# A change to a kernel

A Trainium2 kernel in raw Bass. Each change is traced through the code before it is run; then its result is given, and at the end why.

## The inputs

From the reference program:

~~~python
kernel_name = 'mk_seq_preln_d2_jaxref_r8_2044e9'
~~~

The reference program's inputs, by name, type and shape:

~~~text
L0_attn_hidden_states: float32 [8, 256, 128]
L0_attn_W_qkv: float32 [2048, 128]
L0_attn_conv_w: float32 [2048, 1, 4]
L0_attn_W_z: float32 [1024, 128]
L0_attn_W_b: float32 [16, 128]
L0_attn_W_a: float32 [16, 128]
L0_attn_dt_bias: float32 [16]
L0_attn_A_log: float32 [16]
L0_attn_norm_weight: float32 [64]
L0_attn_W_out: float32 [128, 1024]
L0_ffn_gate_w: float32 [8, 128]
L0_ffn_gate_b: float32 [8]
L0_ffn_w1: float32 [8, 128, 176]
L0_ffn_b1: float32 [8, 176]
L0_ffn_w3: float32 [8, 128, 176]
L0_ffn_b3: float32 [8, 176]
L0_ffn_w2: float32 [8, 176, 128]
L0_ffn_b2: float32 [8, 128]
L0_ffn_sw1: float32 [128, 176]
L0_ffn_sb1: float32 [176]
L0_ffn_sw3: float32 [128, 176]
L0_ffn_sb3: float32 [176]
L0_ffn_sw2: float32 [176, 128]
L0_ffn_sb2: float32 [128]
L1_attn_ln1_g: float32 [128]
L1_attn_ln1_b: float32 [128]
L1_attn_ln2_g: float32 [128]
L1_attn_ln2_b: float32 [128]
L1_attn_Wqkv: float32 [128, 384]
L1_attn_Wo: float32 [128, 128]
L1_attn_W1: float32 [128, 512]
L1_attn_b1: float32 [512]
L1_attn_W2: float32 [512, 128]
L1_attn_b2: float32 [128]
L1_ffn_shared_up: float32 [1, 128, 512]
L1_ffn_shared_down: float32 [1, 512, 128]
L1_ffn_routed_up: float32 [8, 128, 512]
L1_ffn_routed_down: float32 [8, 512, 128]
L1_ffn_router_w: float32 [128, 8]
~~~

## The kernel

This version passes the check below. Parts that the changes do not touch are left out, as marked.

~~~python
from contextlib import ExitStack
import numpy as np
import concourse.bass as bass
from concourse import mybir
F32 = mybir.dt.float32
BF16 = mybir.dt.bfloat16
ALU = mybir.AluOpType
ACT = mybir.ActivationFunctionType
X_AXIS = mybir.AxisListType.X
XY_AXIS = mybir.AxisListType.XY
P = 128
SEQS, SEQ = 8, 256
CH = SEQ // P
PAIRS, G = SEQS // 2, 2 * CH
KH, VH, DH = 8, 16, 64
QK_TILES, V_TILES = 4, 8
MIX = 2 * QK_TILES + V_TILES
NP = MIX // 2
TAPS = 4
BATCH = 4
NB = VH // BATCH
BLOCK = 32
QUADS = P // BLOCK
HEADS = CH * VH
# ... lines 25 to 27 left out
UP0 = 14
AH, AD, AP = 16, 8, 32
AG = 4
HT1 = 4
NEG = -1e30
C_ID, C_UPTO, C_BEYOND = 0, 128, 256
# ... lines 34 to 40 left out
NORMS = ((0, G), (0, CH), (0, CH), (CH, G), (CH, G), (0, G), (0, G))
# ... lines 42 to 51 left out
PROJ_UP, PROJ_DOWN = (1, 2, 3, 5), 6
MLP_DOWN = 5
LEVEL32 = (7, 5)
# ... lines 55 to 64 stand in the diff
ARENA = 44032
AT_MIX, AT_REST = 11520, 13568
AT_PAIR = AT_MIX + UP0 * P
def constants():
# ... lines 69 to 77 left out
    for j in range(CH):
        for q, scale in enumerate((AD ** -0.5, 1.0)):
            at = (j * 2 + q) * AD
# ... lines 81 to 88 left out
        self.engine, self.sem, self.seq, self.per_seq, self.n = engine, sem, seq, per_seq, 0
# ... lines 90 to 95 left out
def program(nc, t, out):
    with ExitStack() as ctx:
# ... lines 98 to 102 left out
        ident, upto, beyond = con[:, C_ID:C_ID + P], con[:, C_UPTO:C_UPTO + P], con[:, C_BEYOND:C_BEYOND + P]
# ... lines 104 to 107 left out
        w_ba = sb("w_ba", [P, 2 * VH])
# ... lines 109 to 128 left out
        h_tok = sb("h_tok", [P, G, P])
# ... lines 130 to 135 left out
        def carve(phase, shape, at=None):
            n = int(np.prod(shape))
            if at is None:
                at = taken[phase]
# ... lines 140 to 146 left out
        at = carve(1, [HEADS, P])
# ... lines 148 to 167 left out
        mix_qk = [carve(1, [2 * QK_TILES, SEQ])]
        mix_v = carve(1, [V_TILES, SEQ])
        hT3 = carve(1, [3, SEQ])
        dm = [carve(1, [HEADS, P])]
# ... lines 172 to 180 left out
        log_decay = [sb(f"log_decay{r}", [P, CH, VH]) for r in range(2)]
        log_beta = [sb(f"log_beta{r}", [P, CH, VH]) for r in range(2)]
        ends = [sb(f"ends{r}", [P, 2, VH]) for r in range(2)]
# ... lines 184 to 186 left out
        k_tok = carve(1, [QK_TILES, P])
        v_tok = carve(1, [CH, VH, DH])
# ... lines 189 to 193 left out
        gm = [inv[:, 16 * r:16 * (r + 1), :].rearrange("p i j -> p (i j)") for r in range(2)]
# ... lines 195 to 197 left out
        hzT = w_eps[:, :, :].rearrange("p (m a) d -> p m (a d)", a=2)
# ... lines 199 to 238 left out
        ps = ctx.enter_context(nc.psum_tensor("ps", [P, 8, 512], F32))
# ... lines 240 to 259 left out
        def after(engine, name, count):
            if count > 0:
                engine.wait_ge(s[name], count)
        def stages(it):
            return 0 <= it < SEQS, 0 <= it + 1 < SEQS, 0 <= it + 2 < SEQS
        def squared(i):
            return dm[i % 2][:, 0:VH // 2, :].rearrange("p h (a d) -> p (h a) d", d=DH)
# ... lines 267 to 273 stand in the diff
            return ap.unsqueeze(1).to_broadcast([ap.shape[0], n, ap.shape[1]])
        def over_last(ap, n):
# ... lines 276 to 289 stand in the diff
            sp.dma_start(x_ln[:, :, :], tokens(t["x"], 0)).then_inc(s["ln_loaded"], 16)
            sp.dma_start(w_ba[:, :], t["w_ba"]).then_inc(s["w_a_in"], 16)
            sp.dma_start(w_mix, t["w_mix"]).then_inc(s["w_a_in"], 16)
# ... lines 293 to 295 left out
            for it in range(-2, SEQS):
# ... lines 297 to 304 left out
                if has_i:
                    sp.wait_ge(s["x_updated"], CH * (it + 1))
# ... lines 307 to 309 left out
                if it + 2 == SEQS - 1:
                    sp.wait_ge(s["mix_psum"], NP * SEQS)
                    sp.dma_start(w1, t["w1"]).then_inc(s["w1_in"], 16)
# ... lines 313 to 335 left out
        def _(pool):
            for dst, name in ((w3[:, :], "w3"), (b1[:, :], "b1"), (b3[:, :], "b3"),
                              (w2[:, :, :], "w2"), (gate_w[:, :], "gate_w")):
                pool.dma_start(dst, t[name]).then_inc(s["w_b_in"], 16)
            pool.dma_start(gate_b[:, :], t["gate_b"].partition_broadcast(P)).then_inc(s["w_b_in"], 16)
# ... lines 341 to 344 left out
            pool.dma_start(w2r[0:H1R, 0:E:2, :], t["w2r"][0:H1R, 0:E // 2, :]).then_inc(s["w_b_in"], 16)
            pool.dma_start(w2r[DH:DH + H1R, 1:E:2, :], t["w2r"][DH:DH + H1R, 0:E // 2, :]).then_inc(s["w_b_in"], 16)
            pool.dma_start(w2r[0:H1R, E, :], t["w2r"][0:H1R, E // 2, :]).then_inc(s["w_b_in"], 16)
            pool.dma_start(b2[0:E + 1, :], t["b2"]).then_inc(s["w_b_in"], 16)
# ... lines 349 to 363 left out
            def masked_decays(n, k):
                c, b = k // NB, k % NB
                if k == 0:
                    pool.wait_ge(s["logdec_ready"], n + 1)
                    after(pool, "uc_ready", n)
                if k == 2:
# ... lines 370 to 377 stand in the diff
                hs = slice(BATCH * b, BATCH * (b + 1))
                pool.tensor_tensor(w_eps[:, hs, :], eps[:, hs, :], over_last(ends[i % 2][:, 1, hs], DH), ALU.mult)\
                    .then_inc(s["we_ready"], 1)
# ... lines 381 to 383 left out
            def inverse_root(i, k):
                lo, hi = NORMS[k]
                pool.wait_ge(s["ln_var"], i * N_LN + k + 1)
                pool.tensor_tensor(rstd[:, lo:hi], var_eps[:, lo:hi], half_power[:, lo:hi], ALU.pow)\
# ... lines 388 to 409 left out
            def pair_layers(it, more):
# ... lines 411 to 419 left out
                pool.tensor_tensor(x2[:, :, :], x2[:, :, :], h_tok[:, :, :], ALU.add).then_inc(s["h_pool"], 1)
# ... lines 421 to 428 left out
        def _(act):
# ... lines 430 to 441 left out
            act.wait_ge(s["alog_split"], 2)
            act.activation(exp_a[:, :, :], exp_a[:, :, :], ACT.Exp).then_inc(s["setup_act"], 1)
            act.wait_ge(s["setup_pool"], 3)
# ... lines 445 to 451 stand in the diff
                act.activation(exp_out[:, :, :], exp_in[:, :, :], ACT.Exp).then_inc(s["exp_done"], 1)
            def decay_matrix(n, k):
                c, b = k // NB, k % NB
                if b == 0:
                    after(act, "o_psum", 4 * (n - 2) + 2 * (c + 1))
# ... lines 457 to 471 stand in the diff
                if p == 0:
                    after(act, "qs_psum", 2 * (f - 1))
                if p == QK_TILES:
                    after(act, "vtok_psum", 4 * f)
                for j in range(2):
                    m = 2 * p + j
                    act.activation(conv_tile(f, m), ps[:, PAIR_BANK[p], j * SEQ:(j + 1) * SEQ], ACT.Copy,
                                   scale=conv_w[:, m, TAPS - 1:TAPS]).then_inc(s["seeded"], 1)
            def silu(f, p):
                act.wait_ge(s["conv_done"], NP * f + p + 1)
                if p < QK_TILES:
                    both = mix_qk[f % 2][:, 2 * p:2 * p + 2, :]
                else:
                    both = mix_v[:, 2 * p - 2 * QK_TILES:2 * p - 2 * QK_TILES + 2, :]
                act.activation(both, both, ACT.Silu).then_inc(s["qk_silu" if p < QK_TILES else "v_silu"], 1)
# ... lines 487 to 498 stand in the diff
                act.wait_ge(s["at_ready"], CH * NB * n + NB * (c + 1))
                after(act, "b32_psum", 2 * n)
                after(act, "um_blocks", QUADS * n)
                for q in range(QUADS):
                    r = slice(BLOCK * q, BLOCK * (q + 1))
                    act.activation(atc[r, hs, :], at[r, hs, r], ACT.Copy).then_inc(s["atc_ready"], 1)
            def solved32(n, c):
                act.wait_ge(s["a32_psum"], 2 * n + c + 1)
                after(act, "b32_psum", 2 * n)
                act.wait_ge(s["sum_psum"], CH * NB * (n + 1))
# ... lines 509 to 514 left out
            def unit_blocks(n, q):
# ... lines 516 to 518 left out
                act.activation(um[r, :, r], uc[r, :, :], ACT.Copy, scale=-1.0).then_inc(s["um_blocks"], 1)
            def merged32(n, c):
# ... lines 521 to 527 left out
                act.activation(um[0:32, hs, 32:64], src[0:32], ACT.Copy, scale=-1.0).then_inc(s["u32_ready"], 1)
# ... lines 529 to 534 left out
            def merged64(n, c, g):
                hs = slice(VH * c + 8 * g, VH * c + 8 * (g + 1))
                act.wait_ge(s["b64_psum"], 4 * n + 2 * c + g + 1)
                act.activation(um[0:64, hs, 64:128], ps[0:64, MERGE64[2 * c + g], :].rearrange("p (h d) -> p h d", d=DH), ACT.Copy)\
                    .then_inc(s["u64_ready"], 1)
            def solutions(i, c):
                if c == 0:
                    after(act, "o_psum", 4 * i)
                else:
                    act.wait_ge(s["o_psum"], 4 * i + 2)
                    act.wait_ge(s["we_ready"], NB * (i + 1))
# ... lines 546 to 555 left out
            def end_state(i):
                act.wait_ge(s["s_psum"], i + 1)
                after(act, "qs_psum", 2 * i)
                act.activation(state[:, :, :], ps[:, 6, :].rearrange("p (a b) -> p a b", b=P), ACT.Copy)\
                    .then_inc(s["s_ready"], 1)
            def squares(i, c):
                act.wait_ge(s["hz_ready"], 4 * i + 2 * (c + 1))
                after(act, "o_var", CH * i + c)
                act.activation(squared(i), hz_slot(i, c), ACT.Square).then_inc(s["hz_sq"], 1)
            def turned_heads(i, c, j):
                act.wait_ge(s["hzT_psum"], 4 * i + 2 * c + j + 1)
                if c == 0:
# ... lines 568 to 574 stand in the diff
                act.activation(hT0, ps[:, FIRST_TURN[i > 0], :], ACT.Copy).then_inc(s["hT_ready"], 1)
            def gate_of_tile(p, k):
                act.wait_ge(s["up_psum"], p * UP0 + k + 1)
                act.activation(gate3[k % 3], ps[:, up_bank(p, k) + 1, :], ACT.Identity, bias=b3[:, UP_ORDER[k]:UP_ORDER[k] + 1])\
                    .then_inc(s["gate_done"], 1)
            def hidden_tiles_of(p, k):
                act.wait_ge(s["prod_ready"], p * UP0 + k + 1)
                act.activation(hid0[:, UP_ORDER[k] - 1:UP_ORDER[k] + 1, :], prod[prod_of(p, k)], ACT.Silu)\
                    .then_inc(s["hid_ready"], 1)
            def router(p, k):
                act.wait_ge(s["shift_ready"], p * N_RT + k + 1)
                act.activation(rexp[:, :, :], logit[:, :, :], ACT.Exp).then_inc(s["rexp_done"], 1)
            for it in range(-2, SEQS):
# ... lines 588 to 661 left out
                if it == SEQS - 2:
                    turned_first(0)
                    act.wait_ge(s["w_b_in"], 16 * 10)
# ... lines 665 to 716 left out
            def pair_layers(it, more):
                def transpose_out(k, gb=None):
                    act.wait_ge(s["hT_psum"], it * N_HT + k + 1)
                    src = ps[:, 7, :]
                    if gb is None:
                        act.activation(hT_m, src, ACT.Copy).then_inc(s["hT_ready"], 1)
                    else:
                        act.activation(hT, src, ACT.Identity, bias=ln_gb[:, 2 * gb + 1:2 * gb + 2],
                                       scale=ln_gb[:, 2 * gb:2 * gb + 1]).then_inc(s["hT_ready"], 1)
# ... lines 726 to 760 left out
                def probabilities(u):
                    if u >= 2:
                        act.wait_ge(s["av_psum"], it * UNITS + u - 1)
                    for j in range(4):
                        act.wait_ge(s["st_psum"], (it * UNITS + u) * 4 + j + 1)
                        act.activation(probsT[u % 2][:, j, :], ps[:, 4 + j, :], ACT.Exp).then_inc(s["probs_ready"], 1)
# ... lines 767 to 777 left out
                act.activation(a_outT, ps[:, 4, :], ACT.Copy).then_inc(s["aoT_ready"], 1)
# ... lines 779 to 797 left out
        def _(pe):
# ... lines 799 to 803 left out
            for bank in LEVEL32:
                for h in range(BATCH):
                    pe.transpose(ps[:, bank, h * P:(h + 1) * P], ident, ident)
# ... lines 807 to 821 stand in the diff
                if has_f:
# ... lines 823 to 831 stand in the diff
                    pe.wait_ge(s["z_done"], 4 * n + j + 1)
                elif has_i:
                    pe.wait_ge(s["hz_ready"], 4 * i + 3 + j)
                pe.matmul(ps[:, (7, 5)[j], :], hT3[:, n % 3, c * P:(c + 1) * P], w_z[:, 512 * j:512 * (j + 1)],
                          start=True, stop=True).then_inc(s["z_psum"], 1)
            def project(f, p, n, has_n):
                if p >= 5:
                    pe.wait_ge(s["conv_done"], NP * f + p - 1)
                elif not has_n:
                    pe.wait_ge(s["exp_in_ready"], f + 1)
                elif p < 2:
                    pe.wait_ge(s["dm_ready"], CH * NB * n + p + 7)
                elif p == 2:
                    pe.wait_ge(s["pt_ready"], CH * NB * (n + 1))
                else:
                    pe.wait_ge(s["vtok_ready"], 4 * (n + 1))
                for j in range(2):
                    m = 2 * p + j
                    mm = pe.matmul(ps[:, PAIR_BANK[p], j * SEQ:(j + 1) * SEQ], w_mix[:, m * P:(m + 1) * P], hT3[:, f % 3, :],
                                   start=True, stop=True)
                mm.then_inc(s["mix_psum"], 1)
            def decay_sums(n, k):
                if k < 2:
                    pe.wait_ge(s["conv_done"], NP * n + k + 1)
                else:
                    pe.wait_ge(s["dm_ready"], CH * NB * n + k - 1)
                pe.matmul(ps[:, k % 2, :].rearrange("p (h n) -> p h n", h=BATCH), causal_bf[:, 0, :],
                          over_heads(ident_bf[:, :], BATCH), start=True, stop=False, skip_group_check=True)
                pe.wait_ge(s["gm_ready"], CH * NB * n + k + 1)
                pe.matmul(ps[:, k % 2, :], beyond, gm[k % NB], start=False, stop=True, skip_group_check=True)\
                    .then_inc(s["sum_psum"], 1)
            def key_products(n, k):
                c, b = k // NB, k % NB
# ... lines 865 to 879 stand in the diff
                if c == 0 and j == 0:
                    pe.wait_ge(s["v_silu"], (NP - QK_TILES) * (n + 1))
                    pe.wait_ge(s["gam_ready"], n + 1)
                    if has_f:
                        pe.wait_ge(s["exp_in_ready"], f + 1)
                elif c == 0:
                    pe.wait_ge(s["pt_ready"], CH * NB * (n + 1))
                elif j == 0:
                    pe.wait_ge(s["ktok_ready"], n + 1)
# ... lines 889 to 900 stand in the diff
                    pe.wait_ge(s["tt_ready"], n + 1)
                pe.wait_ge(s["z_done"], 4 * n + 3 + c)
                for h in range(VH):
                    v = VH * c + h
                    o = slice(BLOCK * h, BLOCK * (h + 1))
                    pe.matmul(ps[32:64, LEVEL32[c], o], at[0:32, v, 32:64], tt[0:32, v, 0:32], start=True, stop=True)
                    mm = pe.matmul(ps[96:128, LEVEL32[c], o], at[64:96, v, 96:128], tt[64:96, v, 0:32], start=True, stop=True)
# ... lines 908 to 927 left out
            def solve64(i, n, g, has_i):
                if g == 0 and has_i:
                    pe.wait_ge(s["x_updated"], CH * i + 1)
# ... lines 931 to 943 left out
            def merge64(n, g):
                pe.wait_ge(s["x64_ready"], 4 * n + 4)
                if g == 1:
                    pe.wait_ge(s["u64_ready"], 4 * n + 1)
                for h in range(8):
                    mm = merge_head64(n, 1, g, h)
                mm.then_inc(s["b64_psum"], 1)
            def solve(i, c, g):
# ... lines 952 to 960 stand in the diff
                        pe.wait_ge(s["qs_done"], 2 * i + 1)
                for h in range(8):
                    v = 8 * g + h
                    mm = pe.matmul(ps[:, 5 + g, h * DH:(h + 1) * DH], um[:, VH * c + v, :], v_tok[:, c, v, :],
# ... lines 965 to 977 left out
            def end_state(i):
                pe.wait_ge(s["ktok_ready"], i + 1)
                pe.wait_ge(s["we_ready"], NB * (i + 1))
# ... lines 981 to 986 left out
            def from_state(i, first, banks, frees, done):
                for free, count in frees:
                    pe.wait_ge(s[free], count)
                for m in range(QK_TILES):
                    for g in range(2):
                        r = DH * g
                        mm = pe.matmul(ps[:, banks[g], m * P:(m + 1) * P], mix_qk[i % 2][r:r + DH, first + m, P:2 * P],
# ... lines 994 to 1015 stand in the diff
                pe.wait_ge(s["hzT_ready"], 4 * i + 2 * (c + 1))
                if c == 1 and has_n:
                    pe.wait_ge(s["u64_ready"], 4 * (i + 2))
                if c == 1:
                    pe.wait_ge(s["hz_ready"], 4 * i + 3)
                for m in range(V_TILES):
                    mm = pe.matmul(ps[:, 6 + c, 0:P], hzT[:, m, :], w_out[:, m, :], start=(m == 0), stop=(m == V_TILES - 1))
                mm.then_inc(s["y_psum"], 1)
            def turn_first(i):
                pe.wait_ge(s["h_ready"], i * N_LN + 1)
                if i == 0:
                    pe.wait_ge(s["dm_ready"], CH * NB * SEQS)
                for c in range(G):
                    mm = pe.transpose(ps[:, FIRST_TURN[i > 0], c * P:(c + 1) * P], h_tok[:, c, :], ident)
                mm.then_inc(s["hT_psum"], 1)
            def route_first(p):
                pe.wait_ge(s["w_b_in"], 16 * 10)
# ... lines 1033 to 1040 stand in the diff
                mm.then_inc(s["lg_psum"], 1)
            def up_tile(p, k):
                if p == 0 and k >= 2:
                    pe.wait_ge(s["prod_ready"], k - 1)
                elif p > 0 and k >= 3:
                    pe.wait_ge(s["prod_ready"], p * UP0 + k - 2)
# ... lines 1047 to 1052 left out
            for it in range(-2, SEQS):
# ... lines 1054 to 1068 left out
                if has_n:
                    decay_sums(n, 7)
                    key_products(n, 6)
# ... lines 1072 to 1082 stand in the diff
                    v_tokens(n, f, 0, 1, has_f)
                if has_i:
                    outputs(i, 0, 0)
# ... lines 1086 to 1091 stand in the diff
                if has_i:
                    pe.wait_ge(s["s_ready"], i + 1)
                    from_state(i, QK_TILES, (7, 5), (("hz_ready", 4 * i + 1), ("hz_ready", 4 * i + 2)), "ks_psum")
# ... lines 1095 to 1097 left out
                if has_f:
                    project(f, 1, n, has_n)
# ... lines 1100 to 1107 left out
                if has_f:
                    project(f, 2, n, has_n)
# ... lines 1110 to 1112 left out
                if has_f:
                    project(f, 3, n, has_n)
                if has_i:
                    outputs(i, 1, 1)
# ... lines 1117 to 1127 stand in the diff
                    project_out(i, n, 0, has_n)
                if has_n:
                    for c in range(CH):
# ... lines 1131 to 1140 left out
                if has_f:
                    decay_sums(f, 0)
                    project(f, 5, n, has_n)
# ... lines 1144 to 1150 stand in the diff
                    project(f, 6, n, has_n)
# ... lines 1152 to 1157 stand in the diff
                if has_n:
                    merge64(n, 0)
                if it == SEQS - 2:
# ... lines 1161 to 1169 left out
                    key_products(f, 2)
                    decay_sums(f, 3)
                if it == SEQS - 1:
# ... lines 1173 to 1180 stand in the diff
                    up_tile(0, 12)
            project_out(SEQS - 1, SEQS, 1, False)
            up_tile(0, 13)
            def pair_layers(it, more):
                def turn_tokens(k, src, ln):
                    pe.wait_ge(s["h_ready"], it * N_LN + ln + 1)
                    for c in range(G):
                        mm = pe.transpose(ps[:, 7, c * P:(c + 1) * P], src[:, c, :], ident)
                    mm.then_inc(s["hT_psum"], 1)
                    pe.wait_ge(s["hT_ready"], it * N_HT + k + 1)
# ... lines 1191 to 1194 left out
                if it > 0:
                    route_first(it)
                    for k in range(UP0):
                        up_tile(it, k)
                else:
                    pe.wait_ge(s["x_updated"], CH * SEQS)
                pe.wait_ge(s["rw_ready"], it * N_RT + 1)
# ... lines 1202 to 1208 stand in the diff
                        pe.wait_ge(s["merged"], it * G + 1)
                    for e in range(E):
                        if c == 0 and e % 2 == 0:
                            pe.wait_ge(s["hid_ready"], it * UP0 // 2 + 3 + e // 2)
                        o = ps[:, DOWN0[c] + e % 2, (e // 2) * P:(e // 2 + 1) * P]
                        pe.matmul(o, hid0[:, e, cs], w2[:, e, :], start=True, stop=False)
                        pe.matmul(o, hid0[:, E + e // 2, cs], w2r[:, e, :], start=False, stop=True)
                    if c == 0:
                        pe.wait_ge(s["hid_ready"], (it + 1) * UP0 // 2)
# ... lines 1218 to 1223 left out
                    pe.matmul(o, rwT[:, cs], b2[:, :], start=False, stop=True).then_inc(s["down_psum"], 1)
# ... lines 1225 to 1416 left out
        def _(dve):
            dve.wait_ge(s["consts_in"], 16)
            dve.tensor_copy(ident_bf[:, :], ident).then_inc(s["setup_dve"], 1)
            dve.tensor_copy(causal_bf[:, :, :], over_heads(con[:, C_CAUSAL:C_CAUSAL + P], AG)).then_inc(s["setup_dve"], 1)
# ... lines 1421 to 1428 left out
            def norm_before(me, src, chunks, prefix):
                lo, hi = chunks
# ... lines 1431 to 1437 left out
                dve.tensor_scalar(var_eps[:, lo:hi], mv[:, lo:hi, 1], 1e-5, None, ALU.add).then_inc(s[prefix + "ln_var"], 1)
            def norm_after(me, src, dst, chunks, prefix, count):
                dve.wait_ge(s[prefix + "ln_rstd"], count)
                for c in range(*chunks):
                    ins = dve.tensor_scalar(dst[:, c, :], src[:, c, :], mv[:, c, 0:1], rstd[:, c:c + 1],
# ... lines 1443 to 1445 left out
                ins.then_inc(s[prefix + "h_ready"], 1)
# ... lines 1447 to 1453 left out
            def convolve(me, f, p):
                dve.wait_ge(s["seeded"], f * MIX + 2 * p + 2)
                for sh in range(1, TAPS):
                    if sh > 1:
                        me.settle()
                    for j in range(2):
                        m = 2 * p + j
                        ins = dve.scalar_tensor_tensor(
                            conv_tile(f, m)[:, sh:SEQ], ps[:, PAIR_BANK[p], j * SEQ:(j + 1) * SEQ - sh],
                            conv_w[:, m, TAPS - 1 - sh:TAPS - sh], conv_tile(f, m)[:, sh:SEQ], ALU.mult, ALU.add)
                        if sh < TAPS - 1:
                            me.did(ins)
                ins.then_inc(s["conv_done"], 1)
# ... lines 1467 to 1473 stand in the diff
                dve.scalar_tensor_tensor(exp_in[:, :, :], pre[:, :, :], -1.0, pre[:, :, :], ALU.mult, ALU.min)\
                    .then_inc(s["exp_in_ready"], 1)
            def log_decays(me, i, part):
                u = exp_out[:, :, :]
                ld = log_decay[i % 2][:, :, :]
# ... lines 1479 to 1493 left out
                if part == 2:
# ... lines 1495 to 1500 left out
                    after(dve, "gm_ready", CH * NB * (i - 1))
                    after(dve, "gam_psum", i - 1)
                    after(dve, "dm_ready", CH * NB * (i - 1))
                    me.did(dve.tensor_scalar(log_beta[i % 2][:, :, :], sp_p[:, :, 0:VH], -1.0, None, ALU.mult))
                    me.did(dve.tensor_tensor(ld, sp_p[:, :, VH:2 * VH], over_heads(exp_a[:, 0, :], CH), ALU.mult))
                    me.settle()
                    me.did(dve.tensor_scalar(ld, ld, 1e4, -1.0, ALU.min, ALU.mult))
                    me.settle()
                    me.did(dve.tensor_tensor(ld, ld, over_heads(exp_a[:, 1, :], CH), ALU.mult))
# ... lines 1510 to 1523 stand in the diff
                if first == 0:
                    dve.wait_ge(s["atc_ready"], 2 * QUADS * (n + 1))
                    assert me.n == 0
                    me.did(dve.transpose(inv, atc[:, :, :].rearrange("p b i -> p i b")))
                for j in range(max(first, 1), last):
# ... lines 1529 to 1531 left out
                    me.did(dve.tensor_tensor(tmp, inv[:, j + 1:BLOCK, j:j + 1].to_broadcast([P, rows, j]),
# ... lines 1533 to 1558 left out
            def sum_squares(me, i, c):
# ... lines 1560 to 1562 left out
                dve.tensor_scalar(ssq[:, :], ssq[:, :], 1.0 / DH, 1e-6, ALU.mult, ALU.add).then_inc(s["o_var"], 1)
# ... lines 1564 to 1567 left out
            def residual(i, c):
# ... lines 1569 to 1572 left out
                dve.tensor_tensor(x_res[:, c, :], ps[:, 6 + c, 0:P], x_in[:, c, :], ALU.add)\
                    .then_inc(s["x_updated"], 1)
# ... lines 1575 to 1596 left out
            def route(me, it, k, with_bias):
# ... lines 1598 to 1636 left out
                dve.tensor_tensor(chosen_weights, score[:, :, :], is2[:, :, :], ALU.mult).then_inc(s["rw_ready"], 1)
            def product_of_tile(p, k):
                dve.wait_ge(s["gate_done"], p * UP0 + k + 1)
                if k % 2 == 0 and k >= (4 if p > 0 else 2):
                    dve.wait_ge(s["hid_ready"], p * UP0 // 2 + k // 2 - (1 if p > 0 else 0))
                dve.scalar_tensor_tensor(prod[prod_of(p, k)][:, k % 2, :], ps[:, up_bank(p, k), :],
                                         b1[:, UP_ORDER[k]:UP_ORDER[k] + 1], gate3[k % 3], ALU.add, ALU.mult)\
                    .then_inc(s["prod_ready"], 1)
            me = Steps(dve, s["first_step"], 0, 0)
            for it in range(-2, SEQS):
# ... lines 1647 to 1724 left out
                if it == SEQS - 2:
                    first_norm(me, 0, 0)
                    first_norm(me, 0, 1)
                    dve.wait_ge(s["w_b_in"], 16 * 10)
# ... lines 1729 to 1738 left out
            def pair_layers(it, more):
                me = me2
                def accumulate(p, e, bank):
# ... lines 1742 to 1749 left out
                    for c in range(G):
                        ins = dve.scalar_tensor_tensor(x_m[:, c, :], ps[:, bank, c * P:(c + 1) * P],
# ... lines 1752 to 1754 left out
                    ins.then_inc(s["mdown_used"], 1)
# ... lines 1756 to 1766 left out
                for half in range(2):
# ... lines 1768 to 1771 left out
                    for e in range(E):
                        for c in chunks:
                            me.settle(0 if e == E - 1 and c == chunks[-1] else CH - 1)
                            o = ps[:, DOWN0[c] + e % 2, (e // 2) * P:(e // 2 + 1) * P]
                            ins = dve.scalar_tensor_tensor(x2[:, c, :], o, rw[:, c, e:e + 1], x2[:, c, :], ALU.mult, ALU.add)
                            if e < E - 1:
                                me.did(ins)
                            else:
                                ins.then_inc(s["merged"], 1)
# ... lines 1781 to 1788 left out
                for c in range(G):
                    dve.wait_ge(s["vaug_ready"], it * G + c + 1)
                    qk = ps[:, c, 0:2 * P].rearrange("p (q h d) -> p q h d", q=2, d=AD)
# ... lines 1792 to 1804 left out
                for u in range(UNITS):
# ... lines 1806 to 1809 left out
                    heads = qk_tok[:, sq * CH + c, 0, AG * g0:AG * (g0 + n), AD].rearrange("p (g j) -> p j g", j=4)
                    dve.tensor_reduce(heads, sc, X_AXIS, ALU.max, negate=True).then_inc(s["max_ready"], 1)
# ... lines 1812 to 1818 left out
                for c in range(G):
# ... lines 1820 to 1823 left out
                    ins = dve.tensor_tensor(a_out[:, c, :, :], av[:, :, 0:AD], over_last(a_den[:, c, :], AD), ALU.mult)
                    if c < G - 1:
                        me.did(ins)
                ins.then_inc(s["aout_ready"], 1)
# ... lines 1828 to 1917 left out
~~~

## The check

Each version is built for the chip and then run in the instruction-level simulator with its race detector on. The run must end, and the outputs must be finite and agree with the reference within bounds. A version can fail by a data race, a semaphore race, a deadlock, NaN or inf, wrong values, a read of memory that it has not written, or a refusal by the build. The simulator fills memory that was never written with NaN and refuses most reads of bytes that still belong to an earlier tile.

## Change 1, to the kernel above

~~~diff
--- before.py
+++ after.py
@@ -55,10 +55,12 @@
 LEVEL64 = (6, 7, 5, 6)
 MERGE64 = (7, 5, 6, 7)
 INV_STEPS = 2 * BLOCK - 2
-PAIR_BANK = (0, 1, 2, 4, 3, 4, 3, 4)
-KK_BANK = (2, 4)
+PAIR_BANK = (0, 1, 3, 4, 2, 4, 2, 4)
+KK_BANKS = ((3, 4), (5, 6))
+HT_BANKS = ((6, 6), (7, 2))
+V_BANKS = (2, 4)
 BA_AT = 256
-FIRST_TURN, FIRST_LOGITS = (0, 7), (4, 6)
+FIRST_TURN, FIRST_LOGITS = (0, 7), (2, 6)
 UP_ORDER = (*range(E, E + 4), *range(E), E + 4, E + 5)
 AHEAD = 1
 DOWN0 = (4, 0, 2, 4)
@@ -267,7 +269,7 @@
         def hz_slot(i, c):
             return hz[:, (CH * i + c) % 3, :, :]
         def up_bank(p, k):
-            return 2 * (k % (3 if p > 0 else 2))
+            return 2 * (k % 3) if p > 0 else 3 * (k % 2)
         def prod_of(p, k):
             return (k // 2) % 2 if p > 0 else 0
         def over_heads(ap, n):
@@ -276,14 +278,16 @@
             return ap.unsqueeze(2).to_broadcast([ap.shape[0], ap.shape[1], n])
         def over_last3(ap, n):
             return ap.unsqueeze(3).to_broadcast([ap.shape[0], ap.shape[1], ap.shape[2], n])
+        def batch_of(ap, b):
+            return ap.rearrange("p (g x a) -> p g x a", g=2, a=2)[:, :, b, :]
+        def batch_rows(ap, c, b):
+            return ap[:, VH * c:VH * (c + 1), :].rearrange("p (g x a) n -> p g x a n", g=2, a=2)[:, :, b, :, :]
         def tokens(dram, seq):
             return dram[bass.ds(seq, 1), :, :].rearrange("a (c p) d -> p (a c) d", p=P)
         def pair(dram, i):
             return dram[bass.ds(2 * i, 2), :, :].rearrange("a (c p) d -> p (a c) d", p=P)
         def conv_tile(f, m):
             return mix_qk[f % 2][:, m, :] if m < 2 * QK_TILES else mix_v[:, m - 2 * QK_TILES, :]
-        def khead(k):
-            return k % QK_TILES, DH * (k // QK_TILES)
         @block.sync
         def _(sp):
             sp.dma_start(con[:, :], t["consts"]).then_inc(s["consts_in"], 16)
@@ -370,8 +374,9 @@
                     after(pool, "b32_psum", 2 * n)
                 if k >= NB:
                     pool.wait_ge(s["sum_psum"], CH * NB * n + k - NB + 1)
-                pool.tensor_tensor(gm[k % NB].rearrange("p (h n) -> p h n", h=BATCH), over_heads(upto, BATCH),
-                                   over_last(log_decay[n % 2][:, c, BATCH * b:BATCH * (b + 1)], P), ALU.mult)\
+                pool.tensor_tensor(gm[k % NB].rearrange("p (g a n) -> p g a n", g=2, a=2),
+                                   upto.unsqueeze(1).unsqueeze(1).to_broadcast([P, 2, 2, P]),
+                                   over_last3(batch_of(log_decay[n % 2][:, c, :], b), P), ALU.mult)\
                     .then_inc(s["gm_ready"], 1)
             def weighted(i, b):
                 pool.wait_ge(s["e_ready"], 4 * i + b // 2 + 1)
@@ -445,7 +450,7 @@
             def turned_norm(f):
                 act.wait_ge(s["d_hT_psum"], f + 1)
                 after(act, "z_psum", 4 * (f - 2))
-                act.activation(hT3[:, f % 3, :], ps[:, 3, 0:SEQ], ACT.Copy).then_inc(s["d_hT_ready"], 1)
+                act.activation(hT3[:, f % 3, :], ps[:, 2, 0:SEQ], ACT.Copy).then_inc(s["d_hT_ready"], 1)
             def exponentials(f):
                 act.wait_ge(s["exp_in_ready"], f + 1)
                 after(act, "logdec_ready", f)
@@ -457,15 +462,15 @@
                     after(act, "o_var", CH * (n - 1))
                 act.wait_ge(s["sum_psum"], CH * NB * n + k + 1)
                 for h in range(BATCH):
-                    v = BATCH * b + h
-                    ins = act.activation(dm[n % 2][:, BATCH * k + h, :], ps[:, k % 2, h * P:(h + 1) * P], ACT.Exp,
+                    v = (VH // 2) * (h // 2) + 2 * b + h % 2
+                    ins = act.activation(dm[n % 2][:, VH * c + v, :], ps[:, k % 2, h * P:(h + 1) * P], ACT.Exp,
                                          bias=log_beta[n % 2][:, c, v:v + 1])
                 ins.then_inc(s["dm_ready"], 1)
             def chunk_ends(n):
                 act.wait_ge(s["gam_psum"], n + 1)
                 after(act, "qs_done", 2 * (n - 1))
                 after(act, "we_ready", NB * (n - 1))
-                act.activation(ends[n % 2][:, :, :], ps[:, 3, 0:2 * VH].rearrange("p (a h) -> p a h", a=2), ACT.Exp)\
+                act.activation(ends[n % 2][:, :, :], ps[:, 2, 0:2 * VH].rearrange("p (a h) -> p a h", a=2), ACT.Exp)\
                     .then_inc(s["gam_ready"], 1)
             def seed(f, p):
                 act.wait_ge(s["mix_psum"], NP * f + p + 1)
@@ -487,12 +492,12 @@
             def v_tokens(n, c, j):
                 act.wait_ge(s["vtok_psum"], 4 * n + 2 * c + j + 1)
                 after(act, "e_psum", 4 * (n - 1) + 2 * (c + 1))
-                act.activation(v_tok[:, c, 8 * j:8 * (j + 1), :], ps[:, 3 + j, :].rearrange("p (a b) -> p a b", b=DH),
+                act.activation(v_tok[:, c, 8 * j:8 * (j + 1), :], ps[:, V_BANKS[j], :].rearrange("p (a b) -> p a b", b=DH),
                                ACT.Copy).then_inc(s["vtok_ready"], 1)
             def k_tokens(n):
                 act.wait_ge(s["ktok_psum"], n + 1)
                 after(act, "s_psum", n)
-                act.activation(k_tok[:, :, :], ps[:, 3, :].rearrange("p (a b) -> p a b", b=P), ACT.Copy)\
+                act.activation(k_tok[:, :, :], ps[:, 2, :].rearrange("p (a b) -> p a b", b=P), ACT.Copy)\
                     .then_inc(s["ktok_ready"], 1)
             def diagonal_blocks(n, c):
                 hs = slice(VH * c, VH * (c + 1))
@@ -568,7 +573,7 @@
                     act.wait_ge(s["r_ready"], 2 * (i + 1))
                 else:
                     act.wait_ge(s["y_psum"], CH * i + 1)
-                act.activation(hzT[:, 4 * j:4 * (j + 1), :], ps[:, (6 if c == 0 else 5 + j), :].rearrange("p (a b) -> p a b", b=P),
+                act.activation(hzT[:, 4 * j:4 * (j + 1), :], ps[:, HT_BANKS[c][j], :].rearrange("p (a b) -> p a b", b=P),
                                ACT.Copy).then_inc(s["hzT_ready"], 1)
             def turned_first(i):
                 act.wait_ge(s["hT_psum"], i * N_HT + 1)
@@ -807,15 +812,16 @@
             def turn_norm(f):
                 pe.wait_ge(s["d_h_ready"], f + 1)
                 after(pe, "conv_done", NP * f - 1)
+                after(pe, "hzT_ready", 4 * (f - 2))
                 for c in range(CH):
-                    mm = pe.transpose(ps[:, 3, c * P:(c + 1) * P], h_tok[:, c, :], ident)
+                    mm = pe.transpose(ps[:, 2, c * P:(c + 1) * P], h_tok[:, c, :], ident)
                 mm.then_inc(s["d_hT_psum"], 1)
             def beta_decay(n, f, has_n):
                 pe.wait_ge(s["d_hT_ready"], f + 1)
                 if has_n:
                     pe.wait_ge(s["gam_ready"], n + 1)
                 for c in range(CH):
-                    mm = pe.matmul(ps[:, 3, BA_AT + 32 * c:BA_AT + 32 * (c + 1)], hT3[:, f % 3, c * P:(c + 1) * P], w_ba[:, :],
+                    mm = pe.matmul(ps[:, 2, BA_AT + 32 * c:BA_AT + 32 * (c + 1)], hT3[:, f % 3, c * P:(c + 1) * P], w_ba[:, :],
                                    start=True, stop=True)
                 mm.then_inc(s["ba_psum"], 1)
             def chunk_ends(n, f, has_f):
@@ -823,9 +829,10 @@
                     pe.wait_ge(s["d_hT_ready"], f + 1)
                 pe.wait_ge(s["logdec_ready"], n + 1)
                 after(pe, "conv_done", NP * (n + 1))
-                pe.matmul(ps[:, 3, 0:VH], upto, log_decay[n % 2][:, 1, :], start=True, stop=True)
-                pe.matmul(ps[:, 3, VH:2 * VH], beyond, log_decay[n % 2][:, 0, :], start=True, stop=False)
-                pe.matmul(ps[:, 3, VH:2 * VH], ident, log_beta[n % 2][:, 0, :], start=False, stop=True)\
+                after(pe, "hzT_ready", 4 * (n - 1))
+                pe.matmul(ps[:, 2, 0:VH], upto, log_decay[n % 2][:, 1, :], start=True, stop=True)
+                pe.matmul(ps[:, 2, VH:2 * VH], beyond, log_decay[n % 2][:, 0, :], start=True, stop=False)
+                pe.matmul(ps[:, 2, VH:2 * VH], ident, log_beta[n % 2][:, 0, :], start=False, stop=True)\
                     .then_inc(s["gam_psum"], 1)
             def gate(i, n, c, j, has_i):
                 if c == 1:
@@ -865,15 +872,15 @@
                 cs = slice(c * P, (c + 1) * P)
                 if k == 0:
                     pe.wait_ge(s["qk_silu"], QK_TILES * (n + 1))
-                    pe.wait_ge(s["conv_done"], NP * n + 3)
+                    pe.wait_ge(s["conv_done"], NP * (n + 1))
                 elif k == 1:
-                    pe.wait_ge(s["conv_done"], NP * (n + 1))
+                    after(pe, "u64_ready", 4 * n)
                 else:
                     pe.wait_ge(s["pt_ready"], CH * NB * n + k - 1)
                 for g in range(2):
-                    m, r = khead(2 * b + g)
-                    mm = pe.matmul(ps[:, KK_BANK[k % 2], 2 * P * g:2 * P * (g + 1)].rearrange("p (q n) -> p q n", q=2),
-                                   mix_qk[n % 2][r:r + DH, QK_TILES + m, cs], mix_qk[n % 2][r:r + DH, m::QK_TILES, cs],
+                    r = DH * g
+                    mm = pe.matmul(ps[:, KK_BANKS[k % 2][g], 0:2 * P].rearrange("p (q n) -> p q n", q=2),
+                                   mix_qk[n % 2][r:r + DH, QK_TILES + b, cs], mix_qk[n % 2][r:r + DH, b::QK_TILES, cs],
                                    start=True, stop=True)
                 mm.then_inc(s["kk_psum"], 1)
             def v_tokens(n, f, c, j, has_f):
@@ -889,12 +896,12 @@
                 else:
                     pe.wait_ge(s["vtok_ready"], 4 * n + 2)
                 for m in range(4):
-                    mm = pe.transpose(ps[:, 3 + j, m * P:(m + 1) * P], mix_v[:, 4 * j + m, c * P:(c + 1) * P], ident)
+                    mm = pe.transpose(ps[:, V_BANKS[j], m * P:(m + 1) * P], mix_v[:, 4 * j + m, c * P:(c + 1) * P], ident)
                 mm.then_inc(s["vtok_psum"], 1)
             def k_tokens(n):
                 pe.wait_ge(s["vtok_ready"], 4 * n + 1)
                 for m in range(QK_TILES):
-                    mm = pe.transpose(ps[:, 3, m * P:(m + 1) * P], mix_qk[n % 2][:, QK_TILES + m, 0:P], ident)
+                    mm = pe.transpose(ps[:, 2, m * P:(m + 1) * P], mix_qk[n % 2][:, QK_TILES + m, 0:P], ident)
                 mm.then_inc(s["ktok_psum"], 1)
             def solve32(i, n, c, has_i):
                 if c == 0:
@@ -952,9 +959,8 @@
                 if c == 0 and g == 0:
                     pe.wait_ge(s["u64_ready"], 4 * (i + 1))
                     pe.wait_ge(s["vtok_ready"], 4 * (i + 1))
-                    after(pe, "hzT_ready", 4 * i - 1)
-                if c == 0 and g == 1:
-                    after(pe, "hzT_ready", 4 * i)
+                    if i + 1 < SEQS:
+                        pe.wait_ge(s["pt_ready"], CH * NB * (i + 2))
                 if c == 1:
                     pe.wait_ge(s["r_ready"], 2 * (i + 1))
                     if g == 1:
@@ -994,22 +1000,24 @@
                                        state[r:r + DH, m, :], start=True, stop=True)
                         if m == QK_TILES - 1:
                             mm.then_inc(s[done], 1)
-            def turn_heads(i, n, c, j, has_n):
+            def turn_heads(i, n, c, j, has_n, has_f):
                 if j == 0:
                     pe.wait_ge(s["hn_ready"], CH * i + c + 1)
                 if c == 0 and j == 0:
                     pe.wait_ge(s["e_ready"], 4 * (i + 1))
                 elif c == 0:
                     pe.wait_ge(s["hzT_ready"], 4 * i + 1)
-                elif has_n:
-                    pe.wait_ge(s["u64_ready"], 4 * n + 2 + j)
                 elif j == 0:
                     pe.wait_ge(s["hz_ready"], 4 * (i + 1))
-                else:
-                    pe.wait_ge(s["x_updated"], CH * i + 1)
+                    if has_n:
+                        pe.wait_ge(s["u64_ready"], 4 * (n + 1))
+                elif has_f:
+                    pe.wait_ge(s["conv_done"], NP * (n + 2))
+                elif has_n:
+                    pe.wait_ge(s["vtok_ready"], 4 * (n + 1))
                 for m in range(4):
                     at_m = 8 * j + 2 * m
-                    mm = pe.transpose(ps[:, (6 if c == 0 else 5 + j), m * P:(m + 1) * P],
+                    mm = pe.transpose(ps[:, HT_BANKS[c][j], m * P:(m + 1) * P],
                                       hz_slot(i, c)[:, at_m:at_m + 2, :].rearrange("p a b -> p (a b)"), ident)
                 mm.then_inc(s["hzT_psum"], 1)
             def project_out(i, n, c, has_n):
@@ -1033,8 +1041,7 @@
                 pe.wait_ge(s["w1_in"], 16)
                 pe.wait_ge(s["hT_ready"], p * N_HT + 1)
                 if p == 0:
-                    pe.wait_ge(s["vtok_ready"], 4 * SEQS)
-                    pe.wait_ge(s["ktok_ready"], SEQS)
+                    pe.wait_ge(s["hzT_ready"], 4 * (SEQS - 1))
                 for c in range(G):
                     mm = pe.matmul(ps[:, FIRST_LOGITS[p > 0], E * c:E * (c + 1)], hT0[:, c * P:(c + 1) * P], gate_w[:, :],
                                    start=True, stop=True)
@@ -1072,11 +1079,10 @@
                     key_products(n, 7)
                 if has_i and i > 0:
                     project_out(i - 1, n, 1, has_n)
+                if has_f:
+                    project(f, 0, n, has_n)
                 if has_i:
                     solve(i, 0, 0)
-                if has_f:
-                    project(f, 0, n, has_n)
-                if has_i:
                     solve(i, 0, 1)
                 if has_n:
                     v_tokens(n, f, 0, 0, has_f)
@@ -1086,6 +1092,7 @@
                     outputs(i, 0, 1)
                     end_state(i)
                 if it == SEQS - 1:
+                    route_first(0)
                     up_tile(0, 5)
                 if has_n:
                     k_tokens(n)
@@ -1117,11 +1124,11 @@
                 if has_f:
                     project(f, 4, n, has_n)
                 if has_i:
-                    turn_heads(i, n, 0, 0, has_n)
+                    turn_heads(i, n, 0, 0, has_n, has_f)
                 if it == SEQS - 1:
                     up_tile(0, 8)
                 if has_i:
-                    turn_heads(i, n, 0, 1, has_n)
+                    turn_heads(i, n, 0, 1, has_n, has_f)
                 if it == SEQS - 1:
                     up_tile(0, 9)
                 if has_i:
@@ -1144,7 +1151,10 @@
                 if has_n:
                     solve_and_merge64(n, 0)
                 if it == SEQS - 2:
-                    route_first(0)
+                    pe.wait_ge(s["w1_in"], 16)
+                    pe.wait_ge(s["w_b_in"], 16 * 10)
+                    pe.wait_ge(s["hT_ready"], 1)
+                    pe.wait_ge(s["pt_ready"], CH * NB * SEQS)
                     up_tile(0, 0)
                 if has_f:
                     decay_sums(f, 1)
@@ -1152,6 +1162,7 @@
                 if has_n:
                     solve_and_merge64(n, 1)
                 if it == SEQS - 2:
+                    pe.wait_ge(s["vtok_ready"], 4 * SEQS)
                     up_tile(0, 1)
                 if has_f:
                     project(f, 7, n, has_n)
@@ -1173,8 +1184,8 @@
                     up_tile(0, 10)
                     up_tile(0, 11)
                 if has_i:
-                    turn_heads(i, n, 1, 0, has_n)
-                    turn_heads(i, n, 1, 1, has_n)
+                    turn_heads(i, n, 1, 0, has_n, has_f)
+                    turn_heads(i, n, 1, 1, has_n, has_f)
                 if it == SEQS - 2:
                     up_tile(0, 4)
                 if it == SEQS - 1:
@@ -1202,7 +1213,7 @@
                 for c in range(G):
                     mm = pe.transpose(ps[0:E + 1, 6, c * P:(c + 1) * P], rw[:, c, :], ident)
                 mm.then_inc(s["rwT_psum"], 1)
-                pe.wait_ge(s["prod_ready"], it * UP0 + UP0 - 2)
+                pe.wait_ge(s["prod_ready"], it * UP0 + (UP0 - 2 if it > 0 else UP0))
                 for c in range(G):
                     cs = slice(c * P, (c + 1) * P)
                     if c == 3:
@@ -1467,7 +1478,7 @@
             def exponents(me, i):
                 dve.wait_ge(s["ba_psum"], i + 1)
                 after(dve, "exp_done", i)
-                ba = ps[:, 3, BA_AT:BA_AT + CH * 2 * VH].rearrange("p (c n) -> p c n", c=CH)
+                ba = ps[:, 2, BA_AT:BA_AT + CH * 2 * VH].rearrange("p (c n) -> p c n", c=CH)
                 me.did(dve.tensor_scalar(pre[:, :, 0:VH], ba[:, :, 0:VH], -1.0, None, ALU.mult))
                 me.did(dve.tensor_tensor(pre[:, :, VH:2 * VH], ba[:, :, VH:2 * VH], over_heads(dt_bias[:, :], CH), ALU.add))
                 me.settle()
@@ -1510,14 +1521,15 @@
                     me.settle()
                     dve.tensor_scalar(ld, ld, -200.0, None, ALU.max).then_inc(s["logdec_ready"], 1)
             def products(me, n, k):
-                heads = slice(BATCH * k, BATCH * (k + 1))
+                c, b = k // NB, k % NB
                 dve.wait_ge(s["kk_psum"], CH * NB * n + k + 1)
                 dve.wait_ge(s["dm_ready"], CH * NB * n + k + 1)
                 if k == 0:
                     after(dve, "a64_psum", 4 * n)
-                qk = ps[:, KK_BANK[k % 2], :].rearrange("p (k q n) -> p k q n", k=2, q=2)
-                d = dm[n % 2][:, heads, :].rearrange("p (k v) n -> p k v n", k=2)
-                dve.tensor_tensor(at[:, heads, :].rearrange("p (k v) n -> p k v n", k=2),
+                lo, hi = KK_BANKS[k % 2]
+                qk = ps[:, lo:hi + 1, 0:2 * P].rearrange("p g (q n) -> p g q n", q=2)
+                d = batch_rows(dm[n % 2], c, b)
+                dve.tensor_tensor(batch_rows(at, c, b),
                                   qk[:, :, 1:2, :].to_broadcast([P, 2, 2, P]), d, ALU.mult).then_inc(s["at_ready"], 1)
                 dve.tensor_tensor(d, qk[:, :, 0:1, :].to_broadcast([P, 2, 2, P]), d, ALU.mult).then_inc(s["pt_ready"], 1)
             def steps_of_inverse(me, n, first, last):
~~~

### Trace

1. The diff, in order.
- PAIR_BANK becomes (0,1,3,4,2,4,2,4). Key products get KK_BANKS, (3,4) for even k and (5,6) for odd k. HT_BANKS is ((6,6),(7,2)), V_BANKS is (2,4), and FIRST_LOGITS[0] moves from 4 to 2.
- `up_bank` for p=0 gives banks 0,1 and 3,4 instead of 0,1 and 2,3.
- `batch_of` and `batch_rows` are new; `khead` is gone.
- Pool `gm`, ACT `dm` and DVE `products` use the new head order.
- `turned_norm`, `chunk_ends`, `beta_decay`, `exponents` and `k_tokens` move from bank 3 to bank 2. `turn_norm` and PE `chunk_ends` gain hzT_ready waits.
- `key_products` changes rows, banks and the k=0 and k=1 waits.
- `solve` swaps its hzT_ready waits for a pt_ready wait. `turn_heads` has new waits.
- `route_first(0)` waits hzT_ready and moves to it=7; its old place gets four waits before `up_tile(0,0)`, and one precedes `up_tile(0,1)`.
- `project(f,0)` precedes `solve(i,0,0)`. The down projection waits for all 14 products at it=0.

2. Does every stage use the same head order? `batch_of` splits 16 heads as 8g+2x+a with x=b, so b=1 gives 2,3,10,11. ACT uses `v = (VH // 2) * (h // 2) + 2 * b + h % 2`; for b=1 and h=0..3 this is 2,3,10,11. The `gm` columns are (g a n), so block h of the sum bank is g=h//2, a=h%2. The PE takes tile b at row 64g, formerly key head b+4g, whose value heads are 2(b+4g)+a = 8g+2b+a. For b=3: 6,7,14,15 everywhere. The order agrees.

3. Are the shapes legal? Pool gets [128,2,2,128] for the output and both inputs, all in SBUF: `upto` with two step-0 dims, and `batch_of(...)` of [128,2,2] extended by `over_last3`. `batch_rows` gives [P,2,2,128] with steps 1024,128,1. The PSUM view `ps[:, lo:hi + 1, 0:2 * P]` is [P,2,2,128], and `qk[:, :, 1:2, :]` broadcasts along a. Only one DVE tensor input is in PSUM. The slice `b::QK_TILES` of 8 tiles gives b and b+4, so q=0 is the query and q=1 the key as before. No operand breaks a rule.

4. Do the two row tiles collide? g=0 uses rows 0-63 and g=1 rows 64-127, which may run concurrently. The Trainium skill's PSUM page says that different row tiles may not write one bank × quadrant at once. Here g=0 writes bank 3 or 5 and g=1 bank 4 or 6. Closed by `KK_BANKS[k % 2][g]`.

5. Do partial waits still cover the reordered heads? `diagonal_blocks` waits at_ready for NB batches of the whole chunk. `decay_matrix` waits at b=0 of each chunk for o_psum 4(n-2)+2(c+1) and o_var 2(n-1), so overwriting heads 8..11 in batch 0 is covered. `products` waits dm_ready 8n+k+1, the same batch. At k=0 a64_psum 4n frees `at`. Closed.

6. Banks 3 and 4. `key_products(f,0)` overwrites pairs 2, 3, 5 and 7; it waits conv_done 8(f+1), all eight pairs. For k=2, pt_ready 8n+1 means batch 0 has been read; k=6 waits 8n+5, batch 4. `project` p=2 waits pt_ready 8(n+1). p=3 waits vtok_ready 4(n+1), after `v_tokens` j=1, which itself waits pt_ready 8(n+1). p=5 and p=7 wait conv_done 8f+4 and 8f+6, past pairs 3 and 5. Closed.

7. Banks 5 and 6. For k=1 the PE waits u64_ready 4f, that is 4(n+1) in the outer loop's n, so all merges from banks 7,5,6,7 are copied. Bank 6 also held `project_out(i,0)`; `solve64` at g=0 waits x_updated 2i+1. The gates in bank 5 were covered by z_done 4n+4 in `solve32`. For k=7 the wait pt_ready 8n+6 frees k=5. `solve(i,0,*)` then waits pt_ready 8(i+2), all products of n. `turn_heads` c=1 no longer uses banks 5,6. For i=7 there is no next sequence and the guard skips it. Could the u64 wait deadlock? It would if `merge64(n,1)` came after `key_products(f,1)`; both calls are in left-out lines. The printed end of the loop has no `merge64(n,1)`, so it precedes `turn_heads(i,1,0)`; its place relative to k=1 is left open.

8. Bank 2. At it=3, i=3, n=4, f=5. `turn_norm(5)` waits conv_done 39, pair 6 of sequence 4, and hzT_ready 12, the last copy of sequence 2. `chunk_ends(4)` waits hzT_ready 12 and conv_done 40. `v_tokens(0,0)` waits gam_ready and exp_in_ready, so the small regions are read. `k_tokens` waits vtok_ready 4n+1. Pair 4 follows p=3's vtok_ready 4(n+1), with k_tokens consumed before the c=1 j=0 tokens through ktok_ready. Pair 6 waits conv_done 8f+5. `turn_heads(3,1,1)` waits conv_done 48, all pairs of 5. At it=6 it waits vtok_ready 32. At it=-2, f=0, `after` makes the new waits vacuous. Closed for the printed calls.

9. Bank 7. `turn_heads(i,1,0)` waits hz_ready 4(i+1) and, with n, u64_ready 4(n+1). `project_out(i,·,1)` reuses bank 7 after hzT_ready 4i+4, both turned halves copied. Closed.

10. The tail. `up_tile(0,0)` uses banks 0,1: the turn of the first pair in bank 0 is freed by hT_ready 1, and pt_ready 64 implies the last decay matrices have been read. The inputs are covered by w1_in and w_b_in. `up_tile(0,1)` uses banks 3,4 after vtok_ready 32; bank 3 is free by pt_ready 64. `up_tile` 13 is in banks 3,4, so the down projection in bank 4 needs product 14: `UP0` supplies it.

11. Are the logits in bank 2 safe at it=7? `route_first(0)` waits hzT_ready 28, past sequence 6; the tokens went with vtok_ready 32. Later `turn_heads(7,1,1)` overwrites bank 2 with no wait of its own for the logit read. Between them `up_tile(0,11)` waits prod_ready 10, a DVE increment. If the DVE reads the logits before product 9, this orders them. Those calls are left out, so neither a race nor a closure can be shown.

12. Can the two reorderings hang? `project(f,0)` waits dm_ready 8n+7, bank 0 after sum 6, and that sum is already issued. `solve` waits for product 7; `key_products(n,7)` and `decay_sums(n,7)` are before it. A cycle needs ACT or DVE to wait on `solve(i,0,0)` before the last batch. Similarly, a DVE wait on lg_psum at it=6 would make the later `route_first` hang. The lines giving those orders are left out, and no printed line makes such a cycle.

13. No printed line yields a fault. The riskiest new access is `turn_heads` c=1 j=1 in bank 2: `conv_done, NP * (n + 2)` closes ordinary trips, while the last trip rests on the unseen DVE order. A hang through the moved `route_first` or the stronger `solve` wait is the other remaining risk. The forecast is a pass.

Verdict before the run: it passes the check (chance of passing: 72 in 100).

### Result

The version passed the check. It also gave the right result on a Trainium2 chip.

## Why change 1 passed

A near version failed with a data race:

~~~text
PsumBankConflict: PSUM bank conflict (core 0): Activation READ(ps) and the earlier PE WRITE(ps) both use PSUM bank 4, partitions 0-31, and nothing orders them: the earlier instruction is PE instruction #3433 and engine Activation is only synchronized with PE instructions through #3428.
Prior Instruction I-7372 :  PE Matmult wait:S[hid_ready]>=3 out=[dt.float32@ps_set+2048:[[4096, 128], [1, 128]]] in=[dt.float32@w2_set:[[1152, 128], [1, 128]], dt.float32@arena_set+13312:[[44032, 128], [1, 128]]] start_tensor_calc=True stop_tensor_calc=False tile_size=(128, 128) tile_position=(0, 0) 
[cut]
~~~

From that version to this one:

~~~diff
--- before.py
+++ after.py
@@ -1214,5 +1214,5 @@
                     mm = pe.transpose(ps[0:E + 1, 6, c * P:(c + 1) * P], rw[:, c, :], ident)
                 mm.then_inc(s["rwT_psum"], 1)
-                pe.wait_ge(s["prod_ready"], it * UP0 + UP0 - 2)
+                pe.wait_ge(s["prod_ready"], it * UP0 + (UP0 - 2 if it > 0 else UP0))
                 for c in range(G):
                     cs = slice(c * P, (c + 1) * P)
~~~

Tile 13 of the first pair is the tight place. `3 * (k % 2)` puts it in banks 3 and 4, and `gate_of_tile` has ACT read bank `up_bank(p, k) + 1`, which is 4. The down projection opens in `DOWN0[0]`, also bank 4. Queue order on the PE says nothing about that ACT read.

The passing line waits for prod_ready 14 at it=0. Product 14 waits for gate_done 14, so the bank 4 read is finished before the first down matmul.

The near version waited only for 12. Its message names a PE matmul reading `w2_set` and `arena_set`, waiting `hid_ready` >= 3, against an ACT read of bank 4. That matches `pe.matmul(o, hid0[:, e, cs], w2[:, e, :], ...)` at c=0, e=0; the ACT instruction is cut, but raising the wait from 12 to 14 takes in products 13 and 14, which wait for the gate reads of tiles 12 and 13, in banks 1 and 4, so the read of bank 4 is the gate of tile 13.

In the kernel before the change, tile 13 was in banks 2 and 3, and so it is for p > 0 now. Bank 4 then belongs to tile 11 when p > 0, which product 12 covers. The rule, that two engines may not touch one bank × quadrant at once, comes from the Trainium skill's PSUM page and from the message.

The trace in hindsight. The forecast was right. Step 10 decided it: "the down projection in bank 4 needs product 14". Step 13 ranked `turn_heads` as riskiest and did not return to this place.

Step 5 is false in "overwriting heads 8..11 in batch 0": batch 0 of chunk 0 writes heads 0, 1, 8 and 9. Its conclusion stands, since the waits come at b == 0 for the chunk.

Steps 7, 11 and 12 rest partly on left-out lines: the place of `merge64(n, 1)`, the DVE's logit read, and the ACT and DVE order. The pass settles that the simulator found no cycle and no race there. The chip run gave the right result, but one run proves no ordering.

To carry over. When a change remaps PSUM banks, recompute which tile last used each bank the next phase opens with, and check that the wait count covers every engine's read of that tile.
